# Embedding lookups, pairwise feature dot products and a three-layer MLP

A Trainium2 kernel in raw Bass, and a series of changes to it. Each change is traced through the code, then its result is given.

The kernel handles 2048 samples in eight pairs of 128-sample tiles. Seventeen features are gathered by the gpsimd queue into `rows` and transposed on the tensor engine; the other ten are looked up by multiplying one-hot matrices, made on the vector engine in a ring of three slots, with tables split into a rounded part and a remainder. The scalar engine drains the three `emb_ps` banks into `emb` and `held` in the order of `BANK_LIST`, the tensor engine forms the Gram products, and the sync queue writes them to DRAM and loads 364 of each sample's products back as `z`, every pair of different features included. Three MLP layers then run one pair behind, through two `mlp_ps` banks. Hand-placed semaphore counts order every engine and DMA.

## The inputs

The reference program's inputs, by name, type and shape:

~~~text
dense_ctx: float32 [2048, 16]
ids: int32 [2048, 27]
tbl_0: float32 [125000, 128]
tbl_1: float32 [12500, 128]
tbl_2: float32 [12500, 128]
tbl_3: float32 [1000, 128]
tbl_4: float32 [12500, 128]
tbl_5: float32 [1000, 128]
tbl_6: float32 [12500, 128]
tbl_7: float32 [1000, 128]
tbl_8: float32 [1000, 128]
tbl_9: float32 [12500, 128]
tbl_10: float32 [1250, 128]
tbl_11: float32 [1000, 128]
tbl_12: float32 [12500, 128]
tbl_13: float32 [1000, 128]
tbl_14: float32 [1000, 128]
tbl_15: float32 [1000, 128]
tbl_16: float32 [1250, 128]
tbl_17: float32 [12500, 128]
tbl_18: float32 [1250, 128]
tbl_19: float32 [12500, 128]
tbl_20: float32 [12500, 128]
tbl_21: float32 [1250, 128]
tbl_22: float32 [1000, 128]
tbl_23: float32 [1000, 128]
tbl_24: float32 [1000, 128]
tbl_25: float32 [1000, 128]
tbl_26: float32 [1000, 128]
W_top1: float32 [367, 512]
b_top1: float32 [512]
W_top2: float32 [512, 256]
b_top2: float32 [256]
W_top3: float32 [256, 1]
~~~

## The kernel

This version passes the check below.

~~~python
from contextlib import ExitStack
import numpy as np
import concourse.bass as bass
from concourse import mybir
F32 = mybir.dt.float32
F32R = mybir.dt.float32r
I32 = mybir.dt.int32
ALU = mybir.AluOpType
ACT = mybir.ActivationFunctionType
P = 128
BATCH = 2048
NF = 27
DIM = 128
DENSE = 16
HID1, HID2 = 512, 256
M1, M2 = HID1 // P, HID2 // P
TILES = 2
PAIR = TILES * P
PAIRS = BATCH // PAIR
LAST = PAIRS - 1
VOCAB_ONEHOT = 1000
ROWS = 125
ROWS_PER = VOCAB_ONEHOT // ROWS
ONEHOT = [3, 5, 7, 8, 11, 13, 14, 15, 22, 23]
GATHERED = [f for f in range(NF) if f not in ONEHOT]
NG, NO = len(GATHERED), len(ONEHOT)
SLOT_FEATURE = GATHERED + ONEHOT
ONEHOT_RING = 3
SET = NO // 2
LOOKUPS = [(0, 0, 2), (1, 0, 1), (1, 1, 2), (0, 2, 2), (1, 3, 2), (0, 4, 2), (1, 5, 2), (0, 6, 2), (1, 7, 1)]
IDS_PARTS = ((0, 3), (3, SET))
EMB_BANKS = 3
TURNS_A_BANK = 4
TURN_BANKS = -(-NG // TURNS_A_BANK)
def list_lookups():
    out, pieces = [], 0
    for group, p0, pairs in LOOKUPS:
        for k in range(group * SET, (group + 1) * SET):
            out.append((p0, k, p0, pairs, pieces))
            pieces += pairs
    return out
LOOKUP_LIST = list_lookups()
def list_banks():
    out = []
    for p in range(PAIRS):
        looks = [("look", i) for i, lookup in enumerate(LOOKUP_LIST) if lookup[0] == p]
        turns = [[("turn", p * TILES + t, n) for n in range(TURN_BANKS)] for t in range(TILES)]
        cut = len(looks) * 3 // 5
        end = len(looks) - 1 if p == 0 else len(looks)
        out += looks[:cut] + turns[0] + looks[cut:end] + turns[1] + looks[end:]
    return out
BANK_LIST = list_banks()
BANK_INDEX = {bank: i for i, bank in enumerate(BANK_LIST)}
HALVES, ABREAST = 2, 2
QUARTERS = HALVES * ABREAST
GROUPS = P // QUARTERS
GRAM_COLS = ABREAST * NF
HALF_ROWS = P // HALVES
GRAM_PART = HALF_ROWS + GRAM_COLS
GROUPS_A_BANK = 8
GRAM_BANKS = 2
TILE_GRAMS = GROUPS // GROUPS_A_BANK
PAIR_GRAMS = TILES * TILE_GRAMS
RUN = TILES * GROUPS
SHIFTS = 14
FIRSTS = NF - 1
STEP_FIRSTS = (9, 9, 8)
STEPS = len(STEP_FIRSTS)
DENSE_PART = 96
MLP_CHUNKS = M1 + M2 + 1
STAGES = 4
NQ = P
QUAD = 1
DENSE_COLUMN = (STEPS - 1) * P + DENSE_PART
def product_place(first, shift):
    step = min(first // STEP_FIRSTS[0], STEPS - 1)
    place = (shift - 1) * STEP_FIRSTS[step] + first - step * STEP_FIRSTS[0]
    if step == STEPS - 1 and place >= DENSE_PART:
        place += DENSE
    return step, place
def folded_pairs():
    seen, out = set(), []
    for first in range(FIRSTS):
        for shift in range(1, SHIFTS + 1):
            row, other = divmod(first * NF + first + shift, NF)
            pair = frozenset((row, other))
            if pair in seen:
                continue
            seen.add(pair)
            step, place = product_place(first, shift)
            slot = row if place >= row else row - NF
            out.append((step * P + place - slot, slot, other))
    assert len(out) == NF * (NF - 1) // 2
    return out
def build(nc, dense_t, ids_rows, ids_onehot, gathered_tables, onehot_tables, w1, w2, w3, b1, b2, out):
    with ExitStack() as ctx:
        def sb(name, shape, dt=F32):
            return ctx.enter_context(nc.sbuf_tensor(name, shape, dt))
        def sem(name):
            return ctx.enter_context(nc.semaphore(name))
        def bank(name):
            return ctx.enter_context(nc.psum_tensor(name, [P, 512], F32))
        idx = sb("idx", [P, PAIRS, TILES * NG], I32)
        ids_b = sb("ids_b", [P, SET * TILES * PAIR], I32)
        rows = sb("rows", [P, TILES, NG, DIM])
        emb = sb("emb", [P, TILES, P, NF])
        gram = sb("gram", [P, ABREAST, NF, RUN])
        z = sb("z", [P, STEPS, PAIR])
        table_hi = sb("table_hi", [P, NO, ROWS_PER, DIM], F32R)
        table_lo = sb("table_lo", [P, NO, ROWS_PER, DIM], F32R)
        onehot = sb("onehot", [P, ONEHOT_RING, ROWS_PER * PAIR], F32R)
        row_id_i = sb("row_id_i", [P, ROWS_PER], I32)
        ident = sb("ident", [P, P])
        w1_sb = sb("w1_sb", [P, STEPS, HID1])
        w2_sb = sb("w2_sb", [P, M1, HID2])
        w3_sb = sb("w3_sb", [P, M2])
        b1_sb = sb("b1_sb", [P, M1])
        b2_sb = sb("b2_sb", [P, M2])
        dense = sb("dense", [P, 2, PAIR])
        held = sb("held", [P, SET, PAIR])
        h1 = sb("h1", [P, M1, PAIR])
        h2 = sb("h2", [P, M2, PAIR])
        y = sb("y", [1, 2, PAIR])
        products = nc.dram_tensor("products", (2, NF, NF, QUARTERS, RUN), F32)
        last_products = nc.dram_tensor("last_products", (TILES, NF, NF, QUARTERS, GROUPS), F32)
        part = ROWS_PER * DIM
        gram_flat = gram[:, :, :, :].rearrange("p s j g -> p (s j g)")
        stages = [gram_flat[0:ROWS, k * part:(k + 1) * part] for k in range(STAGES - 1)]
        stages.append(h1[0:ROWS, :, :].rearrange("p m b -> p (m b)"))
        first_ids_i = h2[0:NO, :, :].rearrange("k p b -> k (p b)").bitcast(I32)
        first_ids = z[0:NO, 0:2, :].rearrange("k p b -> k (p b)")
        emb_ps = [bank(f"emb_ps{i}") for i in range(EMB_BANKS)]
        gram_ps = [bank(f"gram_ps{i}") for i in range(GRAM_BANKS)]
        mlp_ps = [bank(f"mlp_ps{i}") for i in range(2)]
        row_id = bank("row_id")
        spread_ps = mlp_ps
        HALF_TABLE = part // GRAM_BANKS
        idx_loaded = [sem(f"idx_loaded{i}") for i in range(2)]
        ids_first = sem("ids_first")
        ids_first_f = sem("ids_first_f")
        ids_spread = sem("ids_spread")
        ids_loaded = [sem(f"ids_loaded{i}") for i in range(len(IDS_PARTS))]
        table_loaded = [sem(f"table_loaded{i}") for i in range(NO)]
        weights_loaded = sem("weights_loaded")
        dense_loaded = [sem(f"dense_loaded{i}") for i in range(2)]
        dense_placed = sem("dense_placed")
        held_taken = sem("held_taken")
        held_placed = sem("held_placed")
        gathered = [[sem(f"gathered{t}_{i}") for i in range(TURN_BANKS)] for t in range(TILES)]
        ident_steps = sem("ident_steps")
        table_rounded = sem("table_rounded")
        table_shown = sem("table_shown")
        table_split = sem("table_split")
        numbered = sem("numbered")
        onehot_ready = sem("onehot_ready")
        onehot_read = sem("onehot_read")
        turned = sem("turned")
        emb_taken = sem("emb_taken")
        gram_full = sem("gram_full")
        gram_taken = sem("gram_taken")
        products_out = sem("products_out")
        z_loaded = sem("z_loaded")
        last_z_loaded = [sem(f"last_z_loaded{t}") for t in range(TILES)]
        last_products_out = [sem(f"last_products_out{t}") for t in range(TILES)]
        mlp_full = sem("mlp_full")
        mlp_taken = sem("mlp_taken")
        y_stored = [sem(f"y_stored{i}") for i in range(2)]
        Z_LOADS = STEPS + 1
        ROW_PARTS = ((0, 16), (16, NF))
        TABLE_PARTS = ((0, 120), (120, ROWS))
        def turn_bank(n):
            return n * TURNS_A_BANK, min(TURNS_A_BANK, NG - n * TURNS_A_BANK)
        def turns_before(p, t, n=0):
            return (p * TILES + t) * TURN_BANKS + n
        def pieces_by(i):
            return LOOKUP_LIST[i][4] + LOOKUP_LIST[i][3]
        def tile_end(p, t):
            last = BANK_INDEX[("turn", p * TILES + t, TURN_BANKS - 1)]
            looks = [BANK_INDEX[("look", i)] for i, lookup in enumerate(LOOKUP_LIST) if lookup[0] == p]
            return max([last] + looks) + 1
        def ids_place(i):
            _, k, _, pairs, _ = LOOKUP_LIST[i]
            part = 0 if k % SET < IDS_PARTS[0][1] else 1
            first = IDS_PARTS[part][0]
            c0 = first * TILES * PAIR + (k % SET - first) * pairs * PAIR
            return part, c0, c0 + pairs * PAIR
        block = ctx.enter_context(nc.Block())
        @block.sync
        def _(sp):
            def load_ids(n, part):
                group, p0, pairs = LOOKUPS[n]
                k0, k1 = IDS_PARTS[part]
                if n > 2:
                    sp.wait_ge(onehot_ready, pieces_by((n - 1) * SET + k1 - 1))
                c0 = k0 * TILES * PAIR
                width = pairs * PAIR
                sp.dma_start(ids_b[:, c0:c0 + (k1 - k0) * width].rearrange("p (k b) -> p k b", b=width),
                             ids_onehot[group * SET + k0:group * SET + k1, p0 * PAIR:p0 * PAIR + width]
                             .partition_broadcast(P)).then_inc(ids_loaded[part], 16)
            def load_dense(p):
                if p >= 2:
                    sp.wait_ge(dense_placed, p - 1)
                sp.dma_start(dense[DENSE_PART:DENSE_PART + DENSE, p % 2, :], dense_t[:, p * PAIR:(p + 1) * PAIR]
                             ).then_inc(dense_loaded[p % 2], 16)
            def load_table(n):
                if n >= STAGES:
                    sp.wait_ge(table_split, (n - STAGES + 1) * GRAM_BANKS)
                table = onehot_tables[n].rearrange("(p j) d -> p (j d)", j=ROWS_PER)
                for p0, p1 in TABLE_PARTS:
                    sp.dma_start(stages[n % STAGES][p0:p1, :], table[p0:p1, :]).then_inc(table_loaded[n], 16)
            def store_products(p):
                sp.wait_ge(gram_taken, (p + 1) * PAIR_GRAMS)
                for q in range(QUARTERS):
                    half, s = divmod(q, ABREAST)
                    row = half * HALF_ROWS + s * NF
                    sp.dma_start(products[p % 2, :, :, q, :], gram[row:row + NF, s, :, :]).then_inc(products_out, 16)
            def entries(p, step, shift0, shift1):
                first = step * STEP_FIRSTS[0]
                offset = (p % 2) * NF * NF * PAIR + (first * (NF + 1) + shift0) * PAIR
                return bass.AP(products, offset, [[PAIR, shift1 - shift0], [(NF + 1) * PAIR, STEP_FIRSTS[step]],
                                                  [1, PAIR]])
            def store_tile(t):
                sp.wait_ge(gram_taken, LAST * PAIR_GRAMS + (t + 1) * TILE_GRAMS)
                for q in range(QUARTERS):
                    half, s = divmod(q, ABREAST)
                    row = half * HALF_ROWS + s * NF
                    for f0, f1 in ROW_PARTS:
                        sp.dma_start(last_products[t, f0:f1, :, q, :],
                                     gram[row + f0:row + f1, s, :, t * GROUPS:(t + 1) * GROUPS]
                                     ).then_inc(last_products_out[t], 16)
            def tile_entries(t, step, shift0, shift1):
                first = step * STEP_FIRSTS[0]
                offset = t * NF * NF * P + (first * (NF + 1) + shift0) * P
                return bass.AP(last_products, offset, [[P, shift1 - shift0], [(NF + 1) * P, STEP_FIRSTS[step]], [1, P]])
            def load_tile_z(t):
                sp.wait_ge(mlp_full, (LAST - 1) * MLP_CHUNKS + M1)
                sp.wait_ge(last_products_out[t], QUARTERS * len(ROW_PARTS) * 16)
                c0 = t * P
                for step in range(STEPS - 1):
                    n = STEP_FIRSTS[step] * SHIFTS
                    sp.dma_start(z[0:n, step, c0:c0 + P], tile_entries(t, step, 1, SHIFTS + 1)
                                 ).then_inc(last_z_loaded[t], 16)
                split = 1 + DENSE_PART // STEP_FIRSTS[-1]
                sp.dma_start(z[0:DENSE_PART, STEPS - 1, c0:c0 + P], tile_entries(t, STEPS - 1, 1, split)
                             ).then_inc(last_z_loaded[t], 16)
                sp.dma_start(z[DENSE_PART + DENSE:P, STEPS - 1, c0:c0 + P],
                             tile_entries(t, STEPS - 1, split, SHIFTS + 1)).then_inc(last_z_loaded[t], 16)
            def load_z(p):
                if p > 0:
                    sp.wait_ge(mlp_full, (p - 1) * MLP_CHUNKS + M1)
                sp.wait_ge(products_out, (p + 1) * QUARTERS * 16)
                for step in range(STEPS - 1):
                    n = STEP_FIRSTS[step] * SHIFTS
                    sp.dma_start(z[0:n, step, :], entries(p, step, 1, SHIFTS + 1)).then_inc(z_loaded, 16)
                split = 1 + DENSE_PART // STEP_FIRSTS[-1]
                sp.dma_start(z[0:DENSE_PART, STEPS - 1, :], entries(p, STEPS - 1, 1, split)).then_inc(z_loaded, 16)
                sp.dma_start(z[DENSE_PART + DENSE:P, STEPS - 1, :],
                             entries(p, STEPS - 1, split, SHIFTS + 1)).then_inc(z_loaded, 16)
            def store_y(p):
                sp.wait_ge(mlp_taken, (p + (2 if p == LAST else 1)) * MLP_CHUNKS)
                sp.dma_start(out[p * PAIR:(p + 1) * PAIR, :].rearrange("n o -> o n"), y[:, p % 2, :]
                             ).then_inc(y_stored[p % 2], 16)
            sp.dma_start(idx[:, 0, :], ids_rows[0, :, :]).then_inc(idx_loaded[0], 16)
            sp.dma_start(first_ids_i, ids_onehot[:, 0:2 * PAIR]).then_inc(ids_first, 16)
            for n in range(NO):
                load_table(n)
            sp.dma_start(idx[:, 1:PAIRS, :], ids_rows[1:PAIRS, :, :].rearrange("a p f -> p a f")
                         ).then_inc(idx_loaded[1], 16)
            for dst, src in ((w1_sb, w1), (w2_sb, w2), (w3_sb, w3), (b1_sb, b1), (b2_sb, b2)):
                sp.dma_start(dst[:], src).then_inc(weights_loaded, 16)
            load_dense(0)
            load_dense(1)
            for part in range(len(IDS_PARTS)):
                load_ids(2, part)
            for p in range(PAIRS):
                if p > 0:
                    store_products(p - 1)
                    load_z(p - 1)
                    if p + 1 < PAIRS:
                        load_dense(p + 1)
                for n, lookup in enumerate(LOOKUPS):
                    if n > 2 and LOOKUPS[n - 1][1] == p:
                        for part in range(len(IDS_PARTS)):
                            load_ids(n, part)
                if 0 < p < PAIRS - 1:
                    store_y(p - 1)
            store_tile(0)
            load_tile_z(0)
            store_y(LAST - 1)
            store_tile(1)
            load_tile_z(1)
            store_y(LAST)
            for par in range(2):
                sp.wait_ge(y_stored[par], 16 * (PAIRS // 2))
        @block.gpsimd
        def _(pool):
            nc.gpsimd.memset(ident[:], 0.0).then_inc(ident_steps, 1)
            nc.gpsimd.iota(row_id_i[:], pattern=[[1, ROWS_PER]], base=0,
                           channel_multiplier=ROWS_PER).then_inc(ident_steps, 1)
            pool.wait_ge(ident_steps, 2)
            nc.gpsimd.affine_select(out=ident[:], in_=ident[:], compare_op=ALU.not_equal, fill=1.0,
                                    base=0, pattern=[[-1, P]], channel_multiplier=1).then_inc(ident_steps, 1)
            def lookups_done(p, n):
                looks = [i for i, lookup in enumerate(LOOKUP_LIST) if lookup[0] == p]
                pool.wait_ge(onehot_read, pieces_by(looks[len(looks) * n // SET - 1]))
            def keep_back(p, t, n):
                if (t, n) == (0, 0):
                    lookups_done(p, SET)
                elif (t, n) == (0, 2):
                    pool.wait_ge(mlp_full, (p - 1) * MLP_CHUNKS + M1 + M2)
                elif (t, n) == (1, 0):
                    pool.wait_ge(gram_full, (p + 1) * PAIR_GRAMS)
                elif (t, n) == (1, 2):
                    lookups_done(p + 1, 3)
            for p in range(PAIRS):
                if p < 2:
                    pool.wait_ge(idx_loaded[p], 16)
                for t in range(TILES):
                    for n in range(TURN_BANKS):
                        if p == 0 and (t, n) == (1, 2):
                            lookups_done(0, 2)
                        elif p == 1:
                            pool.wait_ge(turned, turns_before(p - 1, t, n + 1))
                        elif p > 1:
                            keep_back(p - 1, t, n)
                        first, size = turn_bank(n)
                        for f in range(first, first + size):
                            col = t * NG + f
                            pool.indirect_dma_start(
                                out=rows[:, t, f, :], out_offset=None, in_=gathered_tables[f],
                                in_offset=bass.IndirectOffsetOnAxis(ap=idx[:, p, col:col + 1], axis=0),
                            ).then_inc(gathered[t][n], 16)
        @block.tensor
        def _(pe):
            def free_emb_bank(bank):
                b = BANK_INDEX[bank]
                if b >= EMB_BANKS:
                    pe.wait_ge(emb_taken, b - EMB_BANKS + 1)
                return emb_ps[b % EMB_BANKS]
            def look_up(i):
                _, k, p0, pairs, piece = LOOKUP_LIST[i]
                ps = free_emb_bank(("look", i))
                if i < NO:
                    pe.wait_ge(table_split, (k + 1) * GRAM_BANKS)
                chunks = ROWS_PER // pairs
                width = pairs * PAIR
                for part in range(pairs):
                    pe.wait_ge(onehot_ready, piece + part + 1)
                    columns = onehot[0:ROWS, (piece + part) % ONEHOT_RING, :].rearrange("p (j b) -> p j b", b=width)
                    for c in range(chunks):
                        j = part * chunks + c
                        nc.tensor.matmul(ps[:, 0:width], table_hi[0:ROWS, k, j, :], columns[:, c, :],
                                         start=j == 0, stop=False)
                        last = nc.tensor.matmul(ps[:, 0:width], table_lo[0:ROWS, k, j, :], columns[:, c, :],
                                                start=False, stop=j == ROWS_PER - 1)
                    last.then_inc(onehot_read, 1)
            def turn(p, t):
                for n in range(TURN_BANKS):
                    ps = free_emb_bank(("turn", p * TILES + t, n))
                    first, size = turn_bank(n)
                    pe.wait_ge(gathered[t][n], (p + 1) * 16 * size)
                    for f in range(size):
                        last = nc.tensor.transpose(ps[:, f * P:(f + 1) * P], rows[:, t, first + f, :], ident[:])
                    last.then_inc(turned, 1)
            def gram_products(p, t):
                pe.wait_ge(emb_taken, tile_end(p, t))
                for i in range(TILE_GRAMS):
                    a = p * PAIR_GRAMS + t * TILE_GRAMS + i
                    if a >= GRAM_BANKS:
                        pe.wait_ge(gram_taken, a - GRAM_BANKS + 1)
                    ps = gram_ps[a % GRAM_BANKS]
                    for b in range(GROUPS_A_BANK):
                        group = i * GROUPS_A_BANK + b
                        for half in range(HALVES):
                            first = group * QUARTERS + half * ABREAST
                            samples = emb[:, t, first:first + ABREAST, :].rearrange("d s f -> d (s f)")
                            last = nc.tensor.matmul(
                                ps[half * HALF_ROWS:half * HALF_ROWS + GRAM_COLS, b * GRAM_COLS:(b + 1) * GRAM_COLS],
                                samples, samples, start=True, stop=True)
                    last.then_inc(gram_full, 1)
            def free_mlp_bank(chunk):
                if chunk >= 2:
                    pe.wait_ge(mlp_taken, chunk - 1)
                return mlp_ps[chunk % 2]
            def layer1(p, chunk, c0, c1):
                pe.wait_ge(dense_placed, p + 1)
                for m in range(M1):
                    ps = free_mlp_bank(chunk + m)
                    for s in range(STEPS):
                        k = P if s == STEPS - 1 else STEP_FIRSTS[s] * SHIFTS
                        last = nc.tensor.matmul(ps[:, 0:c1 - c0], w1_sb[0:k, s, m * P:(m + 1) * P], z[0:k, s, c0:c1],
                                                start=s == 0, stop=s == STEPS - 1)
                    last.then_inc(mlp_full, 1)
            def layer2(chunk, c0, c1):
                pe.wait_ge(mlp_taken, chunk + M1)
                for m in range(M2):
                    ps = free_mlp_bank(chunk + M1 + m)
                    for k in range(M1):
                        last = nc.tensor.matmul(ps[:, 0:c1 - c0], w2_sb[:, k, m * P:(m + 1) * P], h1[:, k, c0:c1],
                                                start=k == 0, stop=k == M1 - 1)
                    last.then_inc(mlp_full, 1)
            def layer3(chunk, c0, c1):
                pe.wait_ge(mlp_taken, chunk + M1 + M2)
                ps = free_mlp_bank(chunk + M1 + M2)
                for k in range(M2):
                    last = nc.tensor.matmul(ps[0:1, 0:c1 - c0], w3_sb[:, k:k + 1], h2[:, k, c0:c1],
                                            start=k == 0, stop=k == M2 - 1)
                last.then_inc(mlp_full, 1)
            def spread_ids(k):
                width = LOOKUP_LIST[k][3] * PAIR
                nc.tensor.matmul(spread_ps[k % len(spread_ps)][0:ROWS, 0:width],
                                 ident[0:NO, k:k + 1].broadcast_to([NO, ROWS]), first_ids[:, 0:width],
                                 start=True, stop=True).then_inc(ids_spread, 1)
            pe.wait_ge(ident_steps, 3)
            pe.wait_ge(ids_first_f, 1)
            for k in range(len(spread_ps)):
                spread_ids(k)
            for p in range(PAIRS):
                looks = [i for i, lookup in enumerate(LOOKUP_LIST) if lookup[0] == p]
                for i in looks:
                    if i == looks[len(looks) * 3 // 5]:
                        turn(p, 0)
                    if p == 0 and i == looks[-1]:
                        turn(p, 1)
                    look_up(i)
                    if i + len(spread_ps) < NO:
                        spread_ids(i + len(spread_ps))
                if p == LAST:
                    gram_products(p, 0)
                if p > 0:
                    if p == 1:
                        pe.wait_ge(weights_loaded, 5 * 16)
                    chunk = (p - 1) * MLP_CHUNKS
                    pe.wait_ge(z_loaded, p * Z_LOADS * 16)
                    layer1(p - 1, chunk, 0, PAIR)
                if 0 < p < LAST:
                    turn(p, 1)
                if p > 0:
                    layer2(chunk, 0, PAIR)
                if p < LAST:
                    gram_products(p, 0)
                if p > 0:
                    layer3(chunk, 0, PAIR)
                if p == LAST:
                    turn(p, 1)
                gram_products(p, 1)
            for t in range(TILES):
                chunk = (LAST + t) * MLP_CHUNKS
                pe.wait_ge(last_z_loaded[t], Z_LOADS * 16)
                layer1(LAST, chunk, t * P, (t + 1) * P)
                layer2(chunk, t * P, (t + 1) * P)
                layer3(chunk, t * P, (t + 1) * P)
        @block.vector
        def _(dve):
            def make_onehot(i, part):
                _, k, p0, pairs, piece = LOOKUP_LIST[i]
                width = pairs * PAIR
                chunks = ROWS_PER // pairs
                if i < NO:
                    dve.wait_ge(ids_spread, k + 1)
                    ids, row = spread_ps[k % len(spread_ps)][0:ROWS, 0:width], row_id_i
                else:
                    loaded, c0, c1 = ids_place(i)
                    dve.wait_ge(ids_loaded[loaded], (i // SET - 1) * 16)
                    ids, row = ids_b[0:ROWS, c0:c1], row_id
                seq = piece + part
                if seq >= ONEHOT_RING:
                    dve.wait_ge(onehot_read, seq - ONEHOT_RING + 1)
                operands = [ids.unsqueeze(1).broadcast_to([ROWS, chunks, width]),
                            row[0:ROWS, part * chunks:(part + 1) * chunks].unsqueeze(2).broadcast_to(
                                [ROWS, chunks, width])]
                if i < NO:
                    operands.reverse()
                nc.vector.tensor_tensor(
                    onehot[0:ROWS, seq % ONEHOT_RING, :].rearrange("p (j b) -> p j b", b=width),
                    *operands, ALU.is_equal).then_inc(onehot_ready, 1)
            dve.wait_ge(ids_first, 16)
            nc.vector.tensor_copy(first_ids, first_ids_i).then_inc(ids_first_f, 1)
            dve.wait_ge(ident_steps, 2)
            nc.vector.tensor_copy(row_id[:, 0:ROWS_PER], row_id_i[:]).then_inc(numbered, 1)
            dve.wait_ge(numbered, 1)
            for n in range(NO):
                make_onehot(n, 0)
                dve.wait_ge(table_loaded[n], 16 * len(TABLE_PARTS))
                for i in range(GRAM_BANKS):
                    dve.wait_ge(table_shown, n * GRAM_BANKS + i + 1)
                    c0 = i * HALF_TABLE
                    nc.vector.tensor_tensor(
                        table_lo[0:ROWS, n, :, :].rearrange("p j d -> p (j d)")[:, c0:c0 + HALF_TABLE],
                        stages[n % STAGES][:, c0:c0 + HALF_TABLE], gram_ps[i][0:ROWS, 0:HALF_TABLE],
                        ALU.subtract).then_inc(table_split, 1)
                for part in range(1, LOOKUP_LIST[n][3]):
                    make_onehot(n, part)
            for i in range(NO, len(LOOKUP_LIST)):
                for part in range(LOOKUP_LIST[i][3]):
                    make_onehot(i, part)
        @block.scalar
        def _(act):
            def round_table(n):
                act.wait_ge(table_loaded[n], 16 * len(TABLE_PARTS))
                rounded = table_hi[0:ROWS, n, :, :].rearrange("p j d -> p (j d)")
                nc.scalar.copy(rounded, stages[n % STAGES]).then_inc(table_rounded, 1)
            def show_table(n):
                rounded = table_hi[0:ROWS, n, :, :].rearrange("p j d -> p (j d)")
                act.wait_ge(table_rounded, n + 1)
                for i in range(GRAM_BANKS):
                    if n > 0:
                        act.wait_ge(table_split, (n - 1) * GRAM_BANKS + i + 1)
                    c0 = i * HALF_TABLE
                    nc.scalar.copy(gram_ps[i][0:ROWS, 0:HALF_TABLE], rounded[:, c0:c0 + HALF_TABLE].bitcast(F32)
                                   ).then_inc(table_shown, 1)
            def take_lookup(i):
                _, k, _, pairs, _ = LOOKUP_LIST[i]
                act.wait_ge(onehot_read, pieces_by(i))
                ps = emb_ps[BANK_INDEX[("look", i)] % EMB_BANKS]
                if pairs == 2:
                    nc.scalar.copy(held[:, k % SET, :], ps[:, PAIR:2 * PAIR]).then_inc(held_taken, 1)
                nc.scalar.copy(emb[:, :, :, NG + k], ps[:, 0:PAIR].rearrange("d (t b) -> d t b", t=TILES)
                               ).then_inc(emb_taken, 1)
            def place_held(p):
                for n, (group, p0, pairs) in enumerate(LOOKUPS):
                    if p0 == p - 1 and pairs == 2:
                        act.wait_ge(held_taken, sum(pairs - 1 for _, _, pairs in LOOKUPS[:n + 1]) * SET)
                        slot = NG + group * SET
                        nc.scalar.copy(emb[:, :, :, slot:slot + SET].rearrange("d t b f -> d (t b) f"),
                                       held[:, :, :].rearrange("d f b -> d b f")).then_inc(held_placed, 1)
                        act.wait_ge(held_placed, sum(pairs - 1 for _, _, pairs in LOOKUPS[:n + 1]))
            def take_turned(p, t):
                for n in range(TURN_BANKS):
                    act.wait_ge(turned, turns_before(p, t, n + 1))
                    first, size = turn_bank(n)
                    ps = emb_ps[BANK_INDEX[("turn", p * TILES + t, n)] % EMB_BANKS]
                    nc.scalar.copy(emb[:, t, :, first:first + size],
                                   ps[:, 0:size * P].rearrange("d (f b) -> d b f", f=size)).then_inc(emb_taken, 1)
            def take_gram(p, t):
                if t == 0 and p > 0:
                    act.wait_ge(products_out, p * QUARTERS * 16)
                for i in range(TILE_GRAMS):
                    a = p * PAIR_GRAMS + t * TILE_GRAMS + i
                    act.wait_ge(gram_full, a + 1)
                    g0 = t * GROUPS + i * GROUPS_A_BANK
                    nc.scalar.copy(
                        gram[0:GRAM_PART, :, :, g0:g0 + GROUPS_A_BANK].rearrange("r s j g -> r (s j) g"),
                        gram_ps[a % GRAM_BANKS][0:GRAM_PART, 0:GROUPS_A_BANK * GRAM_COLS].rearrange(
                            "r (g c) -> r c g", c=GRAM_COLS)).then_inc(gram_taken, 1)
            def take_layer1(chunk, c0, c1):
                for m in range(M1):
                    act.wait_ge(mlp_full, chunk + m + 1)
                    nc.scalar.activation(h1[:, m, c0:c1], mlp_ps[(chunk + m) % 2][:, 0:c1 - c0], ACT.Relu,
                                         bias=b1_sb[:, m:m + 1]).then_inc(mlp_taken, 1)
            def take_layer2(chunk, c0, c1):
                for m in range(M2):
                    act.wait_ge(mlp_full, chunk + M1 + m + 1)
                    nc.scalar.activation(h2[:, m, c0:c1], mlp_ps[(chunk + M1 + m) % 2][:, 0:c1 - c0], ACT.Relu,
                                         bias=b2_sb[:, m:m + 1]).then_inc(mlp_taken, 1)
            def take_layer3(p, chunk, c0, c1):
                act.wait_ge(mlp_full, chunk + MLP_CHUNKS)
                if p >= 2:
                    act.wait_ge(y_stored[p % 2], p // 2 * 16)
                nc.scalar.copy(y[:, p % 2, c0:c1].rearrange("o (g q) -> o q g", q=QUARTERS),
                               mlp_ps[(chunk + M1 + M2) % 2][0:1, 0:c1 - c0].rearrange("o (q g) -> o q g", q=QUARTERS)
                               ).then_inc(mlp_taken, 1)
            def place_dense(p):
                act.wait_ge(dense_loaded[p % 2], (p // 2 + 1) * 16)
                spans = [(0, PAIR)] if p < LAST else [(t * P, (t + 1) * P) for t in range(TILES)]
                for c0, c1 in spans:
                    last = nc.scalar.copy(
                        z[DENSE_PART:DENSE_PART + DENSE, STEPS - 1, c0:c1].rearrange("d (q g) -> d q g", q=QUARTERS),
                        dense[DENSE_PART:DENSE_PART + DENSE, p % 2, c0:c1].rearrange("d (g q) -> d q g", q=QUARTERS))
                last.then_inc(dense_placed, 1)
            ahead = EMB_BANKS + 1
            for n in range(ahead):
                round_table(n)
                if n < 2:
                    show_table(n)
            for p in range(PAIRS):
                place_held(p)
                looks = [i for i, lookup in enumerate(LOOKUP_LIST) if lookup[0] == p]
                for i in looks:
                    if i == looks[len(looks) * 3 // 5]:
                        take_turned(p, 0)
                    if p == 0 and i == looks[-1]:
                        take_turned(p, 1)
                    take_lookup(i)
                    if i + 2 < NO:
                        show_table(i + 2)
                    if i + ahead < NO:
                        round_table(i + ahead)
                if p == LAST:
                    take_gram(p, 0)
                chunk = (p - 1) * MLP_CHUNKS
                if p > 0:
                    take_layer1(chunk, 0, PAIR)
                place_dense(p)
                if 0 < p < LAST:
                    take_turned(p, 1)
                if p > 0:
                    take_layer2(chunk, 0, PAIR)
                if p == 0:
                    act.wait_ge(table_split, NO * GRAM_BANKS)
                if p < LAST:
                    take_gram(p, 0)
                if p > 0:
                    take_layer3(p - 1, chunk, 0, PAIR)
                if p == LAST:
                    take_turned(p, 1)
                take_gram(p, 1)
            for t in range(TILES):
                chunk = (LAST + t) * MLP_CHUNKS
                take_layer1(chunk, t * P, (t + 1) * P)
                take_layer2(chunk, t * P, (t + 1) * P)
                take_layer3(LAST, chunk, t * P, (t + 1) * P)
def layer1_layout(w):
    laid = np.zeros((STEPS, P, HID1), w.dtype)
    for c, row, other in folded_pairs():
        i, j = sorted((SLOT_FEATURE[row], SLOT_FEATURE[other]))
        n = i * NF - i * (i + 1) // 2 + (j - i - 1)
        laid[c // NQ, (c % NQ) * QUAD + row] = w[n]
    q = DENSE_COLUMN % NQ
    laid[DENSE_COLUMN // NQ, q * QUAD:q * QUAD + DENSE] = w[NF * (NF - 1) // 2:]
    return laid.transpose(1, 0, 2)
def kernel(**inputs):
    import concourse.bacc as bacc
    from concourse.bass_utils import run_bass_kernel_spmd
    a = {k: np.asarray(v) for k, v in inputs.items()}
    ids = a["ids"]
    nc = bacc.Bacc("TRN2", target_bir_lowering=False, num_devices=1)
    arrays = {}
    def dram(name, array):
        arrays[name] = np.ascontiguousarray(array)
        return nc.dram_tensor(name, arrays[name].shape, mybir.dt.from_np(arrays[name].dtype),
                              kind="ExternalInput").ap()
    out = nc.dram_tensor("out", (BATCH, 1), F32, kind="ExternalOutput").ap()
    build(
        nc,
        dram("dense_t", a["dense_ctx"].T),
        dram("ids_rows", ids[:, GATHERED].reshape(PAIRS, TILES, P, NG).transpose(0, 2, 1, 3)
             .reshape(PAIRS, P, TILES * NG)),
        dram("ids_onehot", ids[:, ONEHOT].T),
        [dram(f"tbl_{f}_rows", a[f"tbl_{f}"]) for f in GATHERED],
        [dram(f"tbl_{f}_rows", a[f"tbl_{f}"]) for f in ONEHOT],
        dram("w1", layer1_layout(a["W_top1"])),
        dram("w2", a["W_top2"].reshape(M1, P, HID2).transpose(1, 0, 2)),
        dram("w3", a["W_top3"].reshape(M2, P).T),
        dram("b1", a["b_top1"].reshape(M1, P).T),
        dram("b2", a["b_top2"].reshape(M2, P).T),
        out,
    )
    r = run_bass_kernel_spmd(nc, [arrays], core_ids=[0])
    return r.results[0]["out"]
~~~

## The check

Each version is built for the chip and then run in the instruction-level simulator with its race detector on. The run must end, and the outputs must be finite and agree with the reference within bounds. A version can fail by a data race (a PSUM bank conflict among them), a semaphore race, a deadlock, NaN or inf, wrong values, a read of memory that it has not written, or a refusal by the build. The simulator fills memory that was never written with NaN and refuses most reads of bytes that still belong to an earlier tile.

## Change 1, to the kernel above

~~~diff
--- before.py
+++ after.py
@@ -300,29 +300,13 @@
             pool.wait_ge(ident_steps, 2)
             nc.gpsimd.affine_select(out=ident[:], in_=ident[:], compare_op=ALU.not_equal, fill=1.0,
                                     base=0, pattern=[[-1, P]], channel_multiplier=1).then_inc(ident_steps, 1)
-            def lookups_done(p, n):
-                looks = [i for i, lookup in enumerate(LOOKUP_LIST) if lookup[0] == p]
-                pool.wait_ge(onehot_read, pieces_by(looks[len(looks) * n // SET - 1]))
-            def keep_back(p, t, n):
-                if (t, n) == (0, 0):
-                    lookups_done(p, SET)
-                elif (t, n) == (0, 2):
-                    pool.wait_ge(mlp_full, (p - 1) * MLP_CHUNKS + M1 + M2)
-                elif (t, n) == (1, 0):
-                    pool.wait_ge(gram_full, (p + 1) * PAIR_GRAMS)
-                elif (t, n) == (1, 2):
-                    lookups_done(p + 1, 3)
             for p in range(PAIRS):
                 if p < 2:
                     pool.wait_ge(idx_loaded[p], 16)
                 for t in range(TILES):
                     for n in range(TURN_BANKS):
-                        if p == 0 and (t, n) == (1, 2):
-                            lookups_done(0, 2)
-                        elif p == 1:
+                        if p > 0:
                             pool.wait_ge(turned, turns_before(p - 1, t, n + 1))
-                        elif p > 1:
-                            keep_back(p - 1, t, n)
                         first, size = turn_bank(n)
                         for f in range(first, first + size):
                             col = t * NG + f
@@ -489,8 +473,6 @@
                         table_lo[0:ROWS, n, :, :].rearrange("p j d -> p (j d)")[:, c0:c0 + HALF_TABLE],
                         stages[n % STAGES][:, c0:c0 + HALF_TABLE], gram_ps[i][0:ROWS, 0:HALF_TABLE],
                         ALU.subtract).then_inc(table_split, 1)
-                for part in range(1, LOOKUP_LIST[n][3]):
-                    make_onehot(n, part)
             for i in range(NO, len(LOOKUP_LIST)):
                 for part in range(LOOKUP_LIST[i][3]):
                     make_onehot(i, part)
~~~

The change replaces the gather queue's varied waits with one `turned` wait for every pair after the first, and drops the vector loop that calls `make_onehot` for the later parts of the first `NO` lookups. Two things are to be checked: whether `turned` covers the last read of each `rows` slice before its gather, and whether every piece `look_up` consumes is produced in its `onehot` slot.

Gathers of pair `p` overwrite `rows[:, t, f, :]`, up to four features to a bank. The readers are the transposes of `turn(p - 1, t)`, and the last transpose of each bank adds one to `turned`. Turns are issued by pair and then tile, and the Trainium skill's TensorE page says matmuls complete in program order. A count of ((p-1)*2+t)*5+n+1 therefore covers every read of the slice.

The first entry of `LOOKUPS` is `(0, 0, 2)`, so lookups 0 to 4 have two parts and start at pieces 0, 2, 4, 6 and 8. The vector engine now makes only part 0 of each. `make_onehot(0, 0)` fills slot 0. `make_onehot(1, 0)` is piece 2, below `ONEHOT_RING`, so it fills slot 2 without an `onehot_read` wait. `onehot_ready` is then 2.

`look_up(0)` waits for 2 before its part 1 and reads slot 1 % 3 = 1. The first writer of slot 1 is `make_onehot(2, 0)`, piece 4, which waits for `onehot_read` 2, raised by that very part. Slot 1 of `onehot` is read while nothing has written it.

Verdict: it reads memory that it has not written, or goes out of bounds.

Result: the version read memory that it had not written, or went out of bounds.

~~~text
RuntimeError: Attempt to read data for sbuf tensor onehot (id: 14) accessed memory that's uninitialized
~~~

## Change 2, to the kernel above

~~~diff
--- before.py
+++ after.py
@@ -27,7 +27,7 @@
 SLOT_FEATURE = GATHERED + ONEHOT
 ONEHOT_RING = 3
 SET = NO // 2
-LOOKUPS = [(0, 0, 2), (1, 0, 1), (1, 1, 2), (0, 2, 2), (1, 3, 2), (0, 4, 2), (1, 5, 2), (0, 6, 2), (1, 7, 1)]
+LOOKUPS = [(0, 0, 1), (1, 0, 1), (0, 1, 2), (1, 1, 1), (1, 2, 2), (0, 3, 2), (1, 4, 2), (0, 5, 2), (1, 6, 2), (0, 7, 1)]
 IDS_PARTS = ((0, 3), (3, SET))
 EMB_BANKS = 3
 TURNS_A_BANK = 4
@@ -46,8 +46,7 @@
         looks = [("look", i) for i, lookup in enumerate(LOOKUP_LIST) if lookup[0] == p]
         turns = [[("turn", p * TILES + t, n) for n in range(TURN_BANKS)] for t in range(TILES)]
         cut = len(looks) * 3 // 5
-        end = len(looks) - 1 if p == 0 else len(looks)
-        out += looks[:cut] + turns[0] + looks[cut:end] + turns[1] + looks[end:]
+        out += looks[:cut] + turns[0] + looks[cut:] + turns[1]
     return out
 BANK_LIST = list_banks()
 BANK_INDEX = {bank: i for i, bank in enumerate(BANK_LIST)}
@@ -127,13 +126,13 @@
         gram_flat = gram[:, :, :, :].rearrange("p s j g -> p (s j g)")
         stages = [gram_flat[0:ROWS, k * part:(k + 1) * part] for k in range(STAGES - 1)]
         stages.append(h1[0:ROWS, :, :].rearrange("p m b -> p (m b)"))
-        first_ids_i = h2[0:NO, :, :].rearrange("k p b -> k (p b)").bitcast(I32)
-        first_ids = z[0:NO, 0:2, :].rearrange("k p b -> k (p b)")
+        first_ids_i = z[0:NO, 0, :].bitcast(I32)
+        first_ids = z[0:NO, 1, :]
         emb_ps = [bank(f"emb_ps{i}") for i in range(EMB_BANKS)]
         gram_ps = [bank(f"gram_ps{i}") for i in range(GRAM_BANKS)]
         mlp_ps = [bank(f"mlp_ps{i}") for i in range(2)]
         row_id = bank("row_id")
-        spread_ps = mlp_ps
+        spread_ps = [ps[:, c0:c0 + PAIR] for ps in mlp_ps for c0 in (0, PAIR)]
         HALF_TABLE = part // GRAM_BANKS
         idx_loaded = [sem(f"idx_loaded{i}") for i in range(2)]
         ids_first = sem("ids_first")
@@ -261,7 +260,7 @@
                 sp.dma_start(out[p * PAIR:(p + 1) * PAIR, :].rearrange("n o -> o n"), y[:, p % 2, :]
                              ).then_inc(y_stored[p % 2], 16)
             sp.dma_start(idx[:, 0, :], ids_rows[0, :, :]).then_inc(idx_loaded[0], 16)
-            sp.dma_start(first_ids_i, ids_onehot[:, 0:2 * PAIR]).then_inc(ids_first, 16)
+            sp.dma_start(first_ids_i, ids_onehot[:, 0:PAIR]).then_inc(ids_first, 16)
             for n in range(NO):
                 load_table(n)
             sp.dma_start(idx[:, 1:PAIRS, :], ids_rows[1:PAIRS, :, :].rearrange("a p f -> p a f")
@@ -300,29 +299,13 @@
             pool.wait_ge(ident_steps, 2)
             nc.gpsimd.affine_select(out=ident[:], in_=ident[:], compare_op=ALU.not_equal, fill=1.0,
                                     base=0, pattern=[[-1, P]], channel_multiplier=1).then_inc(ident_steps, 1)
-            def lookups_done(p, n):
-                looks = [i for i, lookup in enumerate(LOOKUP_LIST) if lookup[0] == p]
-                pool.wait_ge(onehot_read, pieces_by(looks[len(looks) * n // SET - 1]))
-            def keep_back(p, t, n):
-                if (t, n) == (0, 0):
-                    lookups_done(p, SET)
-                elif (t, n) == (0, 2):
-                    pool.wait_ge(mlp_full, (p - 1) * MLP_CHUNKS + M1 + M2)
-                elif (t, n) == (1, 0):
-                    pool.wait_ge(gram_full, (p + 1) * PAIR_GRAMS)
-                elif (t, n) == (1, 2):
-                    lookups_done(p + 1, 3)
             for p in range(PAIRS):
                 if p < 2:
                     pool.wait_ge(idx_loaded[p], 16)
                 for t in range(TILES):
                     for n in range(TURN_BANKS):
-                        if p == 0 and (t, n) == (1, 2):
-                            lookups_done(0, 2)
-                        elif p == 1:
+                        if p > 0:
                             pool.wait_ge(turned, turns_before(p - 1, t, n + 1))
-                        elif p > 1:
-                            keep_back(p - 1, t, n)
                         first, size = turn_bank(n)
                         for f in range(first, first + size):
                             col = t * NG + f
@@ -407,9 +390,8 @@
                                             start=k == 0, stop=k == M2 - 1)
                 last.then_inc(mlp_full, 1)
             def spread_ids(k):
-                width = LOOKUP_LIST[k][3] * PAIR
-                nc.tensor.matmul(spread_ps[k % len(spread_ps)][0:ROWS, 0:width],
-                                 ident[0:NO, k:k + 1].broadcast_to([NO, ROWS]), first_ids[:, 0:width],
+                nc.tensor.matmul(spread_ps[k % len(spread_ps)][0:ROWS, :],
+                                 ident[0:NO, k:k + 1].broadcast_to([NO, ROWS]), first_ids,
                                  start=True, stop=True).then_inc(ids_spread, 1)
             pe.wait_ge(ident_steps, 3)
             pe.wait_ge(ids_first_f, 1)
@@ -420,11 +402,10 @@
                 for i in looks:
                     if i == looks[len(looks) * 3 // 5]:
                         turn(p, 0)
-                    if p == 0 and i == looks[-1]:
-                        turn(p, 1)
                     look_up(i)
-                    if i + len(spread_ps) < NO:
-                        spread_ids(i + len(spread_ps))
+                    if i % 2 == 1 and i + len(spread_ps) <= NO + 1:
+                        for k in range(i + 3, min(i + 5, NO)):
+                            spread_ids(k)
                 if p == LAST:
                     gram_products(p, 0)
                 if p > 0:
@@ -433,7 +414,7 @@
                     chunk = (p - 1) * MLP_CHUNKS
                     pe.wait_ge(z_loaded, p * Z_LOADS * 16)
                     layer1(p - 1, chunk, 0, PAIR)
-                if 0 < p < LAST:
+                if p < LAST:
                     turn(p, 1)
                 if p > 0:
                     layer2(chunk, 0, PAIR)
@@ -579,8 +560,6 @@
                 for i in looks:
                     if i == looks[len(looks) * 3 // 5]:
                         take_turned(p, 0)
-                    if p == 0 and i == looks[-1]:
-                        take_turned(p, 1)
                     take_lookup(i)
                     if i + 2 < NO:
                         show_table(i + 2)
@@ -592,7 +571,7 @@
                 if p > 0:
                     take_layer1(chunk, 0, PAIR)
                 place_dense(p)
-                if 0 < p < LAST:
+                if p < LAST:
                     take_turned(p, 1)
                 if p > 0:
                     take_layer2(chunk, 0, PAIR)
~~~

The change reorders `LOOKUPS`, moves the first pair's second turn, gates gathers on `turned`, and spreads ids into four half-bank slices of `mlp_ps`. Two things are to be checked: whether the `BANK_LIST` order matches the order in which tensor and scalar engines use `emb_ps`, and whether `make_onehot`'s `ids_spread` wait keeps its read apart from `spread_ids` writes to the same bank.

`list_banks` now lays out pair 0 as six lookups, five banks of tile 0, four lookups and five banks of tile 1. The tensor engine issues `turn(0, 0)` before lookup 6 and `turn(0, 1)` after lookup 9, under `if p < LAST:`. The scalar engine places `take_turned` at the same two points. Later pairs keep the same pattern, so `emb_taken` counts name the right banks.

Entries 0 and 1 of `spread_ps` are columns 0-255 and 256-511 of `mlp_ps[0]`, one 2 KiB bank. The tensor engine issues `spread_ids(0)` to `spread_ids(3)` in a row, each adding one to `ids_spread`. `make_onehot(0, 0)` waits with `dve.wait_ge(ids_spread, k + 1)`, a count of 1, which `spread_ids(0)` alone supplies.

The vector engine then reads columns 0-255 on partitions 0-124 while `spread_ids(1)` writes columns 256-511 on the same partitions. No line orders the two. The Trainium skill's PSUM page forbids two engines in one bank and quadrant at once, disjoint columns included, so this is a real collision on `mlp_ps[0]`.

Verdict: it fails with a data race.

Result: the version failed with a data race.

~~~text
PsumBankConflict: PSUM bank conflict (core 0): DVE READ(mlp_ps0) and the earlier PE WRITE(mlp_ps0) both use PSUM bank 5, partitions 0-31, and nothing orders them: the earlier instruction is PE instruction #2 and engine DVE is only synchronized with PE instructions through #1. Two engines may not access one 2048-byte PSUM bank within the same 32-partition quadrant at the same time, reads included and whether or not their bytes overlap (here partitions 0-124 on PE and 0-124 on DVE): the bank is one single-ported RAM per partition and the hardware does not arbitrate. On trn2 the NEFF runs to completion and NRT reports TRAINIUM_NC_ERROR_TYPE_PSUM_COLLISION (NRT_EXEC_COMPLETED_WITH_ERR, code 1004), a colliding read can return corrupted data and a colliding Activation or DVE write is mostly dropped; measured for every pairing of a PE write, an Activation read or write and a DVE read or write in one block, clean across quadrants and across banks. Order the two with a semaphore wait, or put them on different banks. (neuron-cc's scheduler fences such pairs, in a pass concourse does not run; Tile serializes the accesses to each PSUM bank.)
[cut]
~~~

## Change 3, to the kernel above

~~~diff
--- before.py
+++ after.py
@@ -300,29 +300,13 @@
             pool.wait_ge(ident_steps, 2)
             nc.gpsimd.affine_select(out=ident[:], in_=ident[:], compare_op=ALU.not_equal, fill=1.0,
                                     base=0, pattern=[[-1, P]], channel_multiplier=1).then_inc(ident_steps, 1)
-            def lookups_done(p, n):
-                looks = [i for i, lookup in enumerate(LOOKUP_LIST) if lookup[0] == p]
-                pool.wait_ge(onehot_read, pieces_by(looks[len(looks) * n // SET - 1]))
-            def keep_back(p, t, n):
-                if (t, n) == (0, 0):
-                    lookups_done(p, SET)
-                elif (t, n) == (0, 2):
-                    pool.wait_ge(mlp_full, (p - 1) * MLP_CHUNKS + M1 + M2)
-                elif (t, n) == (1, 0):
-                    pool.wait_ge(gram_full, (p + 1) * PAIR_GRAMS)
-                elif (t, n) == (1, 2):
-                    lookups_done(p + 1, 3)
             for p in range(PAIRS):
                 if p < 2:
                     pool.wait_ge(idx_loaded[p], 16)
                 for t in range(TILES):
                     for n in range(TURN_BANKS):
-                        if p == 0 and (t, n) == (1, 2):
-                            lookups_done(0, 2)
-                        elif p == 1:
+                        if p > 0:
                             pool.wait_ge(turned, turns_before(p - 1, t, n + 1))
-                        elif p > 1:
-                            keep_back(p - 1, t, n)
                         first, size = turn_bank(n)
                         for f in range(first, first + size):
                             col = t * NG + f
~~~

The change deletes `lookups_done` and `keep_back` and makes every gather after the first pair wait on `turned` in their place. Two things are to be checked: whether `turns_before(p - 1, t, n + 1)` covers the last transpose reading the `rows` slice being overwritten, and whether each `gathered[t][n]` count still belongs to one pair when `turn` waits on it.

The gathers write only `rows`, and only the transposes in `turn` read it. The last transpose of each bank carries `last.then_inc(turned, 1)`. The tensor engine issues turns in the order (0,0), (0,1), (1,0), and its matmuls complete in program order. For pair 1, tile 1, bank 0 the gather waits for `turned` 6: five banks of tile 0 and this one. In general the awaited count is reached by the last reader of the overwritten slice, so that slice is free.

Each gather adds 16 to `gathered[t][n]`, so a bank of four adds 64 per pair and bank 4, with one feature, adds 16. `turn` waits for `(p + 1) * 16 * size`. The Trainium skill's DMA page says only the full count shows that all data landed, so an early increment from the next pair would spoil it. The next pair's gather waits for `turned`, which these transposes raise after their own wait has passed, so none is in flight.

The gathers a turn needs stand earlier in the gpsimd queue than the ones waiting for it, so no circle forms.

Verdict: it passes the check.

Result: the version passed the check.

## Change 4, to the kernel above

~~~diff
--- before.py
+++ after.py
@@ -317,12 +317,8 @@
                     pool.wait_ge(idx_loaded[p], 16)
                 for t in range(TILES):
                     for n in range(TURN_BANKS):
-                        if p == 0 and (t, n) == (1, 2):
-                            lookups_done(0, 2)
-                        elif p == 1:
+                        if p > 0:
                             pool.wait_ge(turned, turns_before(p - 1, t, n + 1))
-                        elif p > 1:
-                            keep_back(p - 1, t, n)
                         first, size = turn_bank(n)
                         for f in range(first, first + size):
                             col = t * NG + f
~~~

The change makes each gather after the first pair wait on `turned`, leaving `lookups_done` and `keep_back` defined but uncalled. Two things are to be checked: whether the transposes counted by `turned` include every read of the `rows` slice that a gather overwrites, and whether the gathers can run ahead without mixing two pairs in one `gathered[t][n]` count.

`turn(p, t)` takes `rows[:, t, first + f, :]` bank by bank and signals `turned` on the last transpose of the bank. No other instruction reads `rows`. A gather for pair 5, tile 1, bank 3 waits for `turns_before(4, 1, 4)` = 9*5+4 = 49. Turns are issued by pair, tile and bank, and matmuls complete in program order, so the 49th increment is that of bank 3 in `turn(4, 1)`. Every transpose reading features 12 to 15 of tile 1 has then finished, and the overwrite is ordered.

For a bank of four, `turn` waits for `gathered[t][n]` at 64 for pair 0 and 64 more for each later pair. A gather of pair p+1 adds to that count only after `turned` shows `turn(p, t)` past the bank, and that turn had already waited for its full `(p + 1) * 16 * size`. One pair's increments are thus in flight per bank.

Pair 0 has no earlier reader, so its dropped `lookups_done(0, 2)` protected no data. Pair p's gathers wait on turns whose gathers were queued one pair earlier, so progress is assured.

Verdict: it passes the check.

Result: the version passed the check.

## Change 5, to the kernel above

~~~diff
--- before.py
+++ after.py
@@ -433,7 +433,7 @@
                     chunk = (p - 1) * MLP_CHUNKS
                     pe.wait_ge(z_loaded, p * Z_LOADS * 16)
                     layer1(p - 1, chunk, 0, PAIR)
-                if 0 < p < LAST:
+                if p < LAST:
                     turn(p, 1)
                 if p > 0:
                     layer2(chunk, 0, PAIR)
~~~

The change widens the tensor engine's condition for the later `turn(p, 1)` call from `0 < p < LAST` to `p < LAST`, leaving the other engines as they are. Two things are to be checked: whether each `turn` bank write finds its `emb_ps` bank already drained under `BANK_INDEX`, and whether `turned` counts agree with `turns_before` in `take_turned` and the gather waits.

Pair 0 already runs `turn(p, 1)` under `if p == 0 and i == looks[-1]:`, before `look_up(9)`. With `p < LAST` the tensor engine runs it again after that lookup. `BANK_LIST` holds these banks once, as entries 14 to 18, so the repeat waits for `emb_taken` 12 to 16, which has passed. Its first bank is `emb_ps[2]`, last filled by entry 17. `look_up(9)`, entry 19, waited for only 17, which leaves entry 17's copy out, so that bank is not known to be drained.

The first call raised `turned` to 10. Pair 1's gathers for tile 1, bank 0 wait for `turns_before(0, 1, 1)` = 6, so they may overwrite `rows` from then on. The repeat waits for `gathered[1][0]` at 64, pair 0's old count, while the first new gather takes it to 80. Nothing orders that write to `rows[:, 1, 0, :]` against the repeat's first transpose, which reads it.

That transpose reads `rows` before it writes `emb_ps[2]`, so the race on `rows` is met first. The repeat also leaves `turned` five ahead of every later `turns_before`.

Verdict: it fails with a data race.

Result: the version failed with a data race.

~~~text
RaceCondition: Single-core race (core 0)
READ(rows) without proper synchronization with prior op WRITE(rows) that updates gathered1_0 to 80, but this READ only waited on gathered1_0 >= 64. The prior op is SDMA packets on SWDGE queue 0 (qPoolDynamic) engines 0,1,2,3,4,5,6,7,8,9,10,11,12,13,14,15 (#51 on engine 0).
Prior Instruction I-422 :  PL DMACopy out=[dt.float32@rows_set+2176:[[4352, 128], [1, 128]]] in=[dt.float32@tbl_0_rows_set:[[128, 125000], [1, 128]], dt.int32@idx_set+51:[[272, 128], [1, 1]], R[Pool_last_index_420]] queue=qPoolDynamic mode=Copy oob_is_err=True cce_op=AluOpType.bypass single_packet=False ant_dge_precooked=False  update:S[gathered1_0]+=16
[cut]
~~~
